# A change to a kernel

A Trainium2 kernel in Tile for eight cores. Each change is traced through the code before it is run; then its result is given, and at the end why.

## The inputs

From the reference program:

~~~python
kernel_name = 'mk_flamingo_gated_d1_seqx_r4_1efb4c'
~~~

The reference program's inputs, by name, type and shape, before any split over the cores:

~~~text
x: bfloat16 [8, 256, 512]
ctx_512: bfloat16 [8, 256, 128]
g_xattn: bfloat16 [1]
g_ffn: bfloat16 [1]
L0_xattn_q_norm_w: bfloat16 [512]
L0_xattn_k_norm_w: bfloat16 [128]
L0_xattn_w_out: bfloat16 [512, 512]
L0_ffn_A: bfloat16 [64, 16, 512]
L0_ffn_B: bfloat16 [64, 512, 16]
L0_ffn_W: bfloat16 [512, 512]
L0_ffn_bias: bfloat16 [512]
~~~

## The kernel

This version passes the check below.

~~~python
import math
import numpy as np
import ml_dtypes
import concourse.bass as bass
import concourse.tile as tile
from concourse import mybir
from concourse.libnrt import PhysicalAddress, get_dma_mask_from_physical, logical_to_physical_core_id
BF = mybir.dt.bfloat16
F32 = mybir.dt.float32
ALU = mybir.AluOpType
ACTF = mybir.ActivationFunctionType
AX = mybir.AxisListType
T = 256
C = 512
NT = 2
HD = 32
NEG = -1e30
def input_shard_spec():
    ax = ("core_a", "core_b", "hbm")
    return {"x": (ax, None, None), "ctx_512": (ax, None, None)}
def _consts():
    inv = 1.0 / 10000.0 ** (np.arange(0, HD, 2, dtype=np.float32) / HD)
    fr = np.outer(np.arange(T, dtype=np.float32), inv)
    emb = np.concatenate([fr, fr], -1)
    cos, sin = np.cos(emb), np.sin(emb)
    sgn = np.concatenate([-np.ones(16), np.ones(16)])
    sin = sin * sgn[None]
    cos = cos.reshape(NT, 128, HD).transpose(1, 0, 2).reshape(128, NT * HD)
    sin = sin.reshape(NT, 128, HD).transpose(1, 0, 2).reshape(128, NT * HD)
    p = np.arange(128)
    ident = np.eye(128)
    mq = np.where(p[None, :] > p[:, None], NEG, 0.0)
    mk = mq.T.copy()
    bd = (p[:, None] // 64 == p[None, :] // 64) / 16.0
    ff = (p[:, None] % 64 == np.arange(64)[None, :]) * 1.0
    ones = np.ones((128, 32))
    parts = dict(cos=cos, sin=sin, ident=ident, mq=mq, mk=mk, bd=bd, ff=ff, ones=ones)
    off, o = {}, 0
    for k, v in parts.items():
        off[k] = (o, v.shape[1])
        o += v.shape[1]
    arr = np.concatenate(list(parts.values()), 1).astype(ml_dtypes.bfloat16)
    return arr, off
def kernel(tc, ins, outs):
    nc = tc.nc
    x, ctx = ins["x"], ins["ctx_512"]
    wo_d, A_d, B_d, W_d = (ins[k][:] for k in ("L0_xattn_w_out", "L0_ffn_A", "L0_ffn_B", "L0_ffn_W"))
    out = outs[0][:]
    carr, coff = _consts()
    cdram = nc.inline_tensor(carr)
    X = mybir.AxisListType.X
    import contextlib
    with contextlib.ExitStack() as st:
        sb = st.enter_context(tc.sbuf_pool(name="sb", bufs=1))
        wk = st.enter_context(tc.sbuf_pool(name="wk", bufs=2))
        pt_pool = st.enter_context(tc.sbuf_pool(name="ptp", bufs=6))
        big = st.enter_context(tc.psum_pool(name="big", bufs=3))
        one = st.enter_context(tc.psum_pool(name="one", bufs=2))
        x_sb = sb.tile([128, NT, C], BF, name="x_sb")
        cst = sb.tile([128, carr.shape[1]], BF, name="cst")
        ctx_sb = sb.tile([128, NT, 128], BF, name="ctx_sb")
        qw = sb.tile([128, C], BF, name="qw")
        kw = sb.tile([128, 128], BF, name="kw")
        g2 = sb.tile([128, 2], BF, name="g2")
        bias_b = sb.tile([128, C], BF, name="bias_b")
        w_sb = sb.tile([128, 4, C], BF, name="w_sb")
        wo_sb = sb.tile([128, 4, C], BF, name="wo_sb")
        A_sb = sb.tile([128, 8, C], BF, name="A_sb")
        B_sb = sb.tile([128, 8200], BF, name="B_sb")
        nc.sync.dma_start(out=x_sb[:], in_=x[0].rearrange("(t p) c -> p t c", p=128))
        nc.sync.dma_start(out=ctx_sb[:], in_=ctx[0].rearrange("(t p) c -> p t c", p=128))
        nc.sync.dma_start(out=cst[:], in_=cdram[:, :])
        nc.scalar.dma_start(out=qw[:], in_=ins["L0_xattn_q_norm_w"][:].partition_broadcast(128))
        nc.scalar.dma_start(out=kw[:], in_=ins["L0_xattn_k_norm_w"][:].partition_broadcast(128))
        wo_nat = sb.tile([128, 4, C], BF, name="wo_nat")
        nc.sync.dma_start(out=wo_nat[:], in_=wo_d.rearrange("(a p) e -> p a e", p=128))
        nc.sync.dma_start(out=g2[:, 0:1], in_=ins["g_xattn"][:].partition_broadcast(128))
        nc.sync.dma_start(out=g2[:, 1:2], in_=ins["g_ffn"][:].partition_broadcast(128))
        Av = A_d.rearrange("a (rh r8) h -> rh a r8 h", rh=2)
        nc.sync.dma_start(out=A_sb[0:64], in_=Av[0])
        nc.sync.dma_start(out=A_sb[64:128], in_=Av[1])
        nc.sync.dma_start(out=w_sb[:], in_=W_d.rearrange("(a p) e -> p a e", p=128))
        nc.sync.dma_start(out=bias_b[:], in_=ins["L0_ffn_bias"][:].partition_broadcast(128))
        Bv = B_d.rearrange("a j r -> a (j r)")
        nc.gpsimd.dma_start(out=B_sb[0:64, 8:8200], in_=Bv)
        nc.gpsimd.dma_start(out=B_sb[64:128, 0:8192], in_=Bv)
        def cc(name):
            o, n = coff[name]
            return cst[:, o : o + n]
        ident, bd, ff, ones = cc("ident"), cc("bd"), cc("ff"), cc("ones")
        cosv = cc("cos").rearrange("p (t d) -> p t d", t=NT)
        sinv = cc("sin").rearrange("p (t d) -> p t d", t=NT)
        bcst = sb.tile([128, 2], F32, name="bcst")
        nc.vector.memset(bcst[:, 0:1], 1e-10)
        nc.vector.memset(bcst[:, 1:2], 1e-5)
        ssq = sb.tile([128, NT], F32, name="ssq")
        junk = sb.tile([128, 128], BF, name="junk")
        for t in range(NT):
            nc.scalar.activation(junk[:], ctx_sb[:, t, :], ACTF.Square, accum_out=ssq[:, t : t + 1])
        rk = sb.tile([128, NT], F32, name="rk")
        nc.scalar.activation(rk[:], ssq[:], ACTF.Ln, scale=1.0 / 128, bias=bcst[:, 1:2])
        nc.scalar.activation(rk[:], rk[:], ACTF.Exp, scale=-0.5)
        tg = sb.tile([128, 2], F32, name="tg")
        nc.scalar.activation(tg[:], g2[:], ACTF.Exp, scale=2.0)
        nc.vector.tensor_scalar(tg[:], tg[:], 1.0, None, ALU.add)
        nc.vector.reciprocal(tg[:], tg[:])
        nc.vector.tensor_scalar(tg[:], tg[:], -2.0, 1.0, ALU.mult, ALU.add)
        def bc(ap, shape):
            return ap.to_broadcast(shape) if hasattr(ap, "to_broadcast") else ap.broadcast_to(shape)
        def tables(w, nh, name):
            cw = sb.tile([128, NT, nh * HD], BF, name="c" + name)
            sw = sb.tile([128, NT, nh * HD], BF, name="s" + name)
            w3 = w.rearrange("p (h d) -> p h d", d=HD)
            w4 = w.rearrange("p (h s d) -> p h s d", s=2, d=16)
            for t in range(NT):
                nc.gpsimd.tensor_tensor(
                    cw[:, t, :].rearrange("p (h d) -> p h d", d=HD),
                    w3,
                    cosv[:, t, :].unsqueeze(1).broadcast_to([128, nh, HD]),
                    ALU.mult,
                )
                so = sw[:, t, :].rearrange("p (h s d) -> p h s d", s=2, d=16)
                for s in range(2):
                    nc.gpsimd.tensor_tensor(
                        so[:, :, s, :],
                        w4[:, :, 1 - s, :],
                        sinv[:, t, s * 16 : s * 16 + 16].unsqueeze(1).broadcast_to([128, nh, 16]),
                        ALU.mult,
                    )
            return cw, sw
        ckw, skw = tables(kw[:], 4, "kw")
        cqw, sqw = tables(qw[:], 16, "qw")
        kn = sb.tile([128, NT, 128], BF, name="kn")
        for t in range(NT):
            nc.vector.tensor_scalar(kn[:, t, :], ctx_sb[:, t, :], rk[:, t : t + 1], None, ALU.mult)
        k1 = sb.tile([128, NT, 128], BF, name="k1")
        k2 = sb.tile([128, NT, 128], BF, name="k2")
        kr = sb.tile([128, NT, 128], BF, name="kr")
        nc.vector.tensor_tensor(k1[:], kn[:], ckw[:], ALU.mult)
        for s in range(2):
            v = lambda a: a[:].rearrange("p t (h s d) -> p (t h) s d", s=2, d=16)
            nc.vector.tensor_tensor(v(k2)[:, :, s, :], v(kn)[:, :, 1 - s, :], v(skw)[:, :, s, :], ALU.mult)
        nc.vector.tensor_tensor(kr[:], k1[:], k2[:], ALU.add)
        kT = sb.tile([128, NT * 128], BF, name="kT")
        psk = one.tile([128, 1024], BF, name="tp")
        for t in range(NT):
            nc.tensor.transpose(psk[:, t * 128 : t * 128 + 128], kr[:, t, :], ident)
        nc.scalar.copy(kT[:], psk[:, 0:256])
        qT = sb.tile([128, NT, 4, 128], BF, name="qT")
        for t in range(NT):
            st6 = wk.tile([128, 6], F32, name="st6")
            mv_ = wk.tile([128, 2], F32, name="mv_")
            r = wk.tile([128, 1], F32, name="r")
            nc.vector.bn_stats(st6[:], x_sb[:, t, :])
            nc.vector.bn_aggr(mv_[:], st6[:])
            nc.scalar.activation(r[:], mv_[:, 1:2], ACTF.Ln, scale=1.0 + 1e-5, bias=bcst[:, 0:1])
            nc.scalar.activation(r[:], r[:], ACTF.Exp, scale=-0.5)
            q = wk.tile([128, C], BF, name="q")
            q1 = wk.tile([128, C], BF, name="q1")
            q2 = wk.tile([128, C], BF, name="q2")
            qr = wk.tile([128, C], BF, name="qr")
            nc.vector.tensor_scalar(q[:], x_sb[:, t, :], mv_[:, 0:1], r[:], ALU.subtract, ALU.mult)
            nc.vector.tensor_tensor(q1[:], q[:], cqw[:, t, :], ALU.mult)
            v = lambda a: a.rearrange("p (h s d) -> p h s d", s=2, d=16)
            for s in range(2):
                nc.vector.tensor_tensor(v(q2[:])[:, :, s, :], v(q[:])[:, :, 1 - s, :], v(sqw[:, t, :])[:, :, s, :], ALU.mult)
            vin = lambda a: a[:].rearrange("p (c n d) -> p c n d", c=4, n=4)
            vout = qr[:].rearrange("p (n c d) -> p c n d", c=4, n=4)
            nc.vector.tensor_tensor(vout, vin(q1), vin(q2), ALU.add)
            psq = one.tile([128, 1024], BF, name="tp")
            for n in range(4):
                nc.tensor.transpose(psq[:, n * 128 : n * 128 + 128], qr[:, n * 128 : n * 128 + 128], ident)
            nc.scalar.copy(qT[:, t].rearrange("p n q -> p (n q)"), psq[:, 0:512])
        for a in range(4):
            nc.gpsimd.tensor_copy(
                wo_sb[:, a, :].rearrange("p (n c d) -> p c n d", n=4, c=4),
                wo_nat[:, a, :].rearrange("p (c n d) -> p c n d", c=4, n=4),
            )
        woT = sb.tile([128, 4, C], BF, name="woT")
        for n2 in range(2):
            ps = one.tile([128, 1024], BF, name="tp")
            for k in range(2):
                n = n2 * 2 + k
                for jc in range(4):
                    src = wo_sb[:, jc, n * 128 : n * 128 + 128]
                    nc.tensor.transpose(ps[:, k * 512 + jc * 128 : k * 512 + jc * 128 + 128], src, ident)
            nc.scalar.activation(woT[:, n2 * 2 : n2 * 2 + 2, :].rearrange("p a b -> p (a b)"), ps[:], ACTF.Copy, scale=tg[:, 0:1])
        AT = sb.tile([128, 4, 8, 128], BF, name="AT")
        for hc in range(4):
            ps = one.tile([128, 1024], BF, name="tp")
            for r8 in range(8):
                nc.tensor.transpose(ps[:, r8 * 128 : r8 * 128 + 128], A_sb[:, r8, hc * 128 : hc * 128 + 128], ident)
            nc.vector.tensor_copy(AT[:, hc].rearrange("p a b -> p (a b)"), ps[:])
        WT = sb.tile([128, 4, C], BF, name="WT")
        for h2 in range(2):
            ps = one.tile([128, 1024], BF, name="tp")
            for k in range(2):
                hc = h2 * 2 + k
                for jc in range(4):
                    nc.tensor.transpose(ps[:, k * 512 + jc * 128 : k * 512 + jc * 128 + 128], w_sb[:, jc, hc * 128 : hc * 128 + 128], ident)
            nc.scalar.copy(WT[:, h2 * 2 : h2 * 2 + 2, :].rearrange("p a b -> p (a b)"), ps[:])
        tgb = sb.tile([128, C], F32, name="tgb")
        nc.gpsimd.tensor_scalar(tgb[:], bias_b[:], tg[:, 1:2], None, ALU.mult)
        mq4 = cc("mq").unsqueeze(1)
        mk4 = cc("mk").unsqueeze(1).broadcast_to([128, 4, 128])
        scale = 1.0 / math.sqrt(HD)
        mine = sb.tile([128, NT, C], BF, name="mine")
        nm = sb.tile([128, NT, 16], BF, name="nm")
        for t in range(NT):
            nk = (t + 1) * 128
            hb = 8 if t == 0 else 4
            for i in range(16 // hb):
                psA = big.tile([128, hb, nk], F32, name="big")
                for b in range(2):
                    m = hb // 2
                    nc.tensor.matmul(
                        psA[:, b * m : b * m + m, t * 128 : t * 128 + 128],
                        ident,
                        mq4.broadcast_to([128, m, 128]),
                        start=True,
                        stop=False,
                        skip_group_check=True,
                    )
                for h in range(hb):
                    c, n = divmod(i * hb + h, 4)
                    nc.tensor.matmul(
                        psA[:, h, :],
                        qT[32 * c : 32 * c + 32, t, n, :],
                        kT[32 * c : 32 * c + 32, 0:nk],
                        start=False,
                        stop=True,
                        skip_group_check=True,
                    )
                nc.vector.tensor_reduce(nm[:, t, i * hb : i * hb + hb], psA[:], X, ALU.max, negate=True)
            units = [(c, kt) for c in range(4) for kt in range(t + 1)]
            pts = {}
            for u in range(0, len(units), 2):
                psS = big.tile([128, 2, 4, 128], F32, name="big")
                PT = pt_pool.tile([128, 2, 4, 128], BF, name="PT")
                for k in range(2):
                    c, kt = units[u + k]
                    nc.tensor.matmul(psS[:, k], kT[32 * c : 32 * c + 32, kt * 128 : kt * 128 + 128], qT[32 * c : 32 * c + 32, t, :, :], start=True, stop=False, skip_group_check=True)
                    if kt == t:
                        nc.tensor.matmul(psS[:, k], ident, mk4, start=False, stop=False, skip_group_check=True)
                    for n in range(4):
                        nc.tensor.matmul(psS[:, k, n, :], nm[:, t, c * 4 + n : c * 4 + n + 1].broadcast_to([128, 128]), ident, start=False, stop=True, skip_group_check=True)
                    pts[c, kt] = PT[:, k].rearrange("p n q -> p (n q)")
                nc.scalar.activation(PT[:].rearrange("p a n q -> p (a n q)"), psS[:].rearrange("p a n q -> p (a n q)"), ACTF.Exp, scale=scale)
            psO = big.tile([128, 2, 512], F32, name="big")
            for c in range(4):
                for kt in range(t + 1):
                    for w in range(2):
                        lhs = ctx_sb[:, kt, 32 * c : 32 * c + 32] if w == 0 else ones
                        nc.tensor.matmul(psO[32 * c : 32 * c + 32, w, :], lhs, pts[c, kt], start=kt == 0, stop=kt == t, skip_group_check=True, tile_position=(0, 32 * c))
            rs = wk.tile([128, 512], F32, name="rs")
            nc.scalar.activation(rs[:], psO[:, 1, :], ACTF.Ln)
            nc.scalar.activation(rs[:], rs[:], ACTF.Exp, scale=-1.0)
            OT = wk.tile([128, 4, 128], BF, name="OT")
            nc.vector.tensor_tensor(OT[:].rearrange("p n q -> p (n q)"), psO[:, 0, :], rs[:], ALU.mult)
            psX = one.tile([128, 512], F32, name="tp")
            for n in range(4):
                nc.tensor.matmul(psX[:], OT[:, n, :], woT[:, n, :], start=n == 0, stop=n == 3)
            x2 = wk.tile([128, C], F32, name="x2")
            s2 = wk.tile([128, 1], F32, name="s2")
            nc.vector.scalar_tensor_tensor(x2[:], psX[:], 1.0, x_sb[:, t, :], ALU.mult, ALU.add, accum_out=s2[:])
            xc = wk.tile([128, C], BF, name="xc")
            nc.vector.tensor_scalar(xc[:], x2[:], 512.0, s2[:], ALU.mult, ALU.subtract)
            x2b = wk.tile([128, C], F32, name="x2b")
            nc.gpsimd.tensor_tensor(x2b[:], x2[:], tgb[:], ALU.add)
            r2 = wk.tile([128, 1], F32, name="r2")
            junk2 = wk.tile([128, C], BF, name="junk2")
            nc.scalar.activation(junk2[:], xc[:], ACTF.Square, scale=1.0 / 512, accum_out=r2[:])
            nc.scalar.activation(r2[:], r2[:], ACTF.Ln, scale=1.0 / 512, bias=bcst[:, 1:2])
            nc.scalar.activation(r2[:], r2[:], ACTF.Exp, scale=-0.5)
            nc.vector.tensor_scalar(r2[:], r2[:], tg[:, 1:2], 1.0 / 512, ALU.mult, ALU.mult)
            psx = one.tile([128, 1024], BF, name="tp")
            for hc in range(4):
                nc.tensor.transpose(psx[:, hc * 128 : hc * 128 + 128], xc[:, hc * 128 : hc * 128 + 128], ident)
            xT = wk.tile([128, 4, 128], BF, name="xT")
            nc.vector.tensor_copy(xT[:].rearrange("p a b -> p (a b)"), psx[:, 0:512])
            psV = big.tile([128, 8, 128], F32, name="big")
            for r8 in range(8):
                for hc in range(4):
                    nc.tensor.matmul(psV[:, r8, :], AT[:, hc, r8, :], xT[:, hc, :], start=hc == 0, stop=hc == 3)
            sq = wk.tile([128, 8, 128], BF, name="sq")
            nc.scalar.activation(sq[:].rearrange("p a b -> p (a b)"), psV[:].rearrange("p a b -> p (a b)"), ACTF.Square, scale=1.0 / 512)
            psN = one.tile([128, 64], F32, name="tp")
            for r8 in range(8):
                nc.tensor.matmul(psN[:], sq[:, r8, :], ff, start=r8 == 0, stop=r8 == 7)
            top = wk.tile([128, 8], F32, name="top")
            nc.vector.max(top[:], psN[:])
            mask = wk.tile([128, 2, 64], BF, name="mask")
            nc.vector.tensor_scalar(mask[:], psN[:].unsqueeze(1).broadcast_to([128, 2, 64]), top[:, 3:4], None, ALU.is_ge)
            psM = one.tile([128, 128], F32, name="tp")
            nc.tensor.matmul(psM[:], mask[:].rearrange("p a b -> p (a b)"), ident)
            mE = wk.tile([128, 128], BF, name="mE")
            nc.vector.tensor_copy(mE[:], psM[:])
            mE8 = mE[:].unsqueeze(1).broadcast_to([128, 8, 128])
            mv = wk.tile([128, 8, 128], BF, name="mv")
            nc.vector.tensor_tensor(mv[:], psV[:], mE8, ALU.mult)
            psE = big.tile([128, 8, 128], F32, name="big")
            for k in range(2):
                nc.tensor.matmul(psE[:, k * 4 : k * 4 + 4, :], bd, mv[:, k * 4 : k * 4 + 4, :])
            u = wk.tile([128, 8, 128], BF, name="u")
            nc.vector.tensor_tensor(u[:], psE[:], mE8, ALU.mult)
            psF = one.tile([128, 512], F32, name="tp")
            for hc in range(4):
                nc.tensor.matmul(psF[:], xT[:, hc, :], WT[:, hc, :], start=hc == 0, stop=False)
            Bs = B_sb[:, 8:8200].rearrange("p (j r) -> p j r", r=16)
            for r8 in range(8):
                nc.tensor.matmul(psF[:], u[:, r8, :], Bs[:, :, r8], start=False, stop=r8 == 7)
            nc.vector.scalar_tensor_tensor(mine[:, t, :], psF[:], r2[:], x2b[:], ALU.mult, ALU.add)
        recv = sb.tile([128, 8, NT, C], BF, name="recv")
        outv = out.rearrange("r (t p) c -> p r t c", p=128)
        with tc.collective(replica_groups=[list(range(8))], shared_outs=[recv[:]], sems=1) as col:
            for arm in tc.SwitchCoreId([mybir.EngineType.Pool], n=128):
                rank = arm.logical % 8
                dst_phys = logical_to_physical_core_id(arm.logical - rank, arm.node_id_4, trn_type="TRN2")
                pa = PhysicalAddress.from_phys(dst_phys, node_id=arm.node_id_4)
                mask_ = get_dma_mask_from_physical(arm.pa.phys, dst_phys)
                if rank != 0:
                    eng = [e for e in range(16) if mask_ >> e & 1]
                    col.remote_dma(recv[:, rank], mine[:], remote_sem=col.sems[0], pid=pa.pnc, routing_id=pa.rid, dma_engine_mask=sum(1 << e for e in eng[:8]))
                else:
                    col.wait_entry_barrier(synchronizes=[recv[:]])
                    col.wait_inc(col.sems[0], 7 * 8, acquire=[recv[:]])
                    nc.gpsimd.dma_start(out=outv[:, 1:8], in_=recv[:, 1:8])
                    nc.gpsimd.dma_start(out=outv[:, 0], in_=mine[:])
~~~

## The check

Each version is built for the chip and then run in the instruction-level simulator with its race detector on. The run must end, and the outputs must be finite and agree with the reference within bounds. A version can fail by a data race, a semaphore race, a deadlock, NaN or inf, wrong values, a read of memory that it has not written, or a refusal by the build. The simulator fills memory that was never written with NaN and refuses most reads of bytes that still belong to an earlier tile. Tile gives a tile its slot at its first write; tiles of one tag take their slots in the order in which the code first writes them, while other ready work may be reordered; a deadlock over slots is found when the kernel is built.

## Change 1, to the kernel above

~~~diff
--- before.py
+++ after.py
@@ -1,3 +1,4 @@
+import contextlib
 import math
 import numpy as np
 import ml_dtypes
@@ -9,12 +10,12 @@
 F32 = mybir.dt.float32
 ALU = mybir.AluOpType
 ACTF = mybir.ActivationFunctionType
-AX = mybir.AxisListType
+ENG = mybir.EngineType
 T = 256
 C = 512
 NT = 2
 HD = 32
-NEG = -1e30
+EPS = 1e-5
 def input_shard_spec():
     ax = ("core_a", "core_b", "hbm")
     return {"x": (ax, None, None), "ctx_512": (ax, None, None)}
@@ -29,12 +30,9 @@
     sin = sin.reshape(NT, 128, HD).transpose(1, 0, 2).reshape(128, NT * HD)
     p = np.arange(128)
     ident = np.eye(128)
-    mq = np.where(p[None, :] > p[:, None], NEG, 0.0)
-    mk = mq.T.copy()
     bd = (p[:, None] // 64 == p[None, :] // 64) / 16.0
     ff = (p[:, None] % 64 == np.arange(64)[None, :]) * 1.0
-    ones = np.ones((128, 32))
-    parts = dict(cos=cos, sin=sin, ident=ident, mq=mq, mk=mk, bd=bd, ff=ff, ones=ones)
+    parts = dict(cos=cos, sin=sin, ident=ident, bd=bd, ff=ff)
     off, o = {}, 0
     for k, v in parts.items():
         off[k] = (o, v.shape[1])
@@ -48,14 +46,11 @@
     out = outs[0][:]
     carr, coff = _consts()
     cdram = nc.inline_tensor(carr)
-    X = mybir.AxisListType.X
-    import contextlib
     with contextlib.ExitStack() as st:
         sb = st.enter_context(tc.sbuf_pool(name="sb", bufs=1))
         wk = st.enter_context(tc.sbuf_pool(name="wk", bufs=2))
-        pt_pool = st.enter_context(tc.sbuf_pool(name="ptp", bufs=6))
-        big = st.enter_context(tc.psum_pool(name="big", bufs=3))
-        one = st.enter_context(tc.psum_pool(name="one", bufs=2))
+        big = st.enter_context(tc.psum_pool(name="big", bufs=2))
+        one = st.enter_context(tc.psum_pool(name="one", bufs=4))
         x_sb = sb.tile([128, NT, C], BF, name="x_sb")
         cst = sb.tile([128, carr.shape[1]], BF, name="cst")
         ctx_sb = sb.tile([128, NT, 128], BF, name="ctx_sb")
@@ -67,199 +62,184 @@
         wo_sb = sb.tile([128, 4, C], BF, name="wo_sb")
         A_sb = sb.tile([128, 8, C], BF, name="A_sb")
         B_sb = sb.tile([128, 8200], BF, name="B_sb")
-        nc.sync.dma_start(out=x_sb[:], in_=x[0].rearrange("(t p) c -> p t c", p=128))
+        mine = [sb.tile([128, C], BF, name=f"mine{t}") for t in range(NT)]
+        recv = [sb.tile([128, 8, C], BF, name=f"recv{t}") for t in range(NT)]
+        outv = out.rearrange("r (t p) c -> p r t c", p=128)
+        st.enter_context(tc.manual_schedule())
+        xv = x[0].rearrange("(t p) c -> p t c", p=128)
         nc.sync.dma_start(out=ctx_sb[:], in_=ctx[0].rearrange("(t p) c -> p t c", p=128))
-        nc.sync.dma_start(out=cst[:], in_=cdram[:, :])
-        nc.scalar.dma_start(out=qw[:], in_=ins["L0_xattn_q_norm_w"][:].partition_broadcast(128))
+        nc.scalar.dma_start(out=cst[:], in_=cdram[:, :])
+        nc.sync.dma_start(out=x_sb[:, 0], in_=xv[:, 0])
         nc.scalar.dma_start(out=kw[:], in_=ins["L0_xattn_k_norm_w"][:].partition_broadcast(128))
-        wo_nat = sb.tile([128, 4, C], BF, name="wo_nat")
-        nc.sync.dma_start(out=wo_nat[:], in_=wo_d.rearrange("(a p) e -> p a e", p=128))
-        nc.sync.dma_start(out=g2[:, 0:1], in_=ins["g_xattn"][:].partition_broadcast(128))
-        nc.sync.dma_start(out=g2[:, 1:2], in_=ins["g_ffn"][:].partition_broadcast(128))
+        nc.sync.dma_start(out=qw[:], in_=ins["L0_xattn_q_norm_w"][:].partition_broadcast(128))
+        nc.scalar.dma_start(out=g2[:, 0:1], in_=ins["g_xattn"][:].partition_broadcast(128))
+        nc.sync.dma_start(out=x_sb[:, 1], in_=xv[:, 1])
+        nc.sync.dma_start(out=wo_sb[:], in_=wo_d.rearrange("(a p) e -> p a e", p=128))
         Av = A_d.rearrange("a (rh r8) h -> rh a r8 h", rh=2)
         nc.sync.dma_start(out=A_sb[0:64], in_=Av[0])
         nc.sync.dma_start(out=A_sb[64:128], in_=Av[1])
+        nc.sync.dma_start(out=g2[:, 1:2], in_=ins["g_ffn"][:].partition_broadcast(128))
         nc.sync.dma_start(out=w_sb[:], in_=W_d.rearrange("(a p) e -> p a e", p=128))
         nc.sync.dma_start(out=bias_b[:], in_=ins["L0_ffn_bias"][:].partition_broadcast(128))
         Bv = B_d.rearrange("a j r -> a (j r)")
-        nc.gpsimd.dma_start(out=B_sb[0:64, 8:8200], in_=Bv)
-        nc.gpsimd.dma_start(out=B_sb[64:128, 0:8192], in_=Bv)
+        nc.sync.dma_start(out=B_sb[0:64, 8:8200], in_=Bv)
+        nc.sync.dma_start(out=B_sb[64:128, 0:8192], in_=Bv)
         def cc(name):
             o, n = coff[name]
             return cst[:, o : o + n]
-        ident, bd, ff, ones = cc("ident"), cc("bd"), cc("ff"), cc("ones")
+        ident, bd, ff = cc("ident"), cc("bd"), cc("ff")
         cosv = cc("cos").rearrange("p (t d) -> p t d", t=NT)
         sinv = cc("sin").rearrange("p (t d) -> p t d", t=NT)
-        bcst = sb.tile([128, 2], F32, name="bcst")
-        nc.vector.memset(bcst[:, 0:1], 1e-10)
-        nc.vector.memset(bcst[:, 1:2], 1e-5)
+        nc.scalar.preload_act_table_set("exp_and_others")
+        krz = sb.tile([128, NT, 4, 128], BF, name="krz")
+        vau = sb.tile([128, NT, 4, 34], BF, name="vau")
+        nc.gpsimd.memset(krz[:], 0.0)
+        nc.gpsimd.memset(vau[:, :, :, 32:34], 1.0)
+        def flat(ap):
+            n = len(ap.shape)
+            return ap if n == 2 else ap.rearrange("p a b -> p (a b)") if n == 3 else ap.rearrange("p a b c -> p (a b c)")
         ssq = sb.tile([128, NT], F32, name="ssq")
         junk = sb.tile([128, 128], BF, name="junk")
+        rk = sb.tile([128, NT], F32, name="rk")
         for t in range(NT):
             nc.scalar.activation(junk[:], ctx_sb[:, t, :], ACTF.Square, accum_out=ssq[:, t : t + 1])
-        rk = sb.tile([128, NT], F32, name="rk")
-        nc.scalar.activation(rk[:], ssq[:], ACTF.Ln, scale=1.0 / 128, bias=bcst[:, 1:2])
-        nc.scalar.activation(rk[:], rk[:], ACTF.Exp, scale=-0.5)
-        tg = sb.tile([128, 2], F32, name="tg")
-        nc.scalar.activation(tg[:], g2[:], ACTF.Exp, scale=2.0)
-        nc.vector.tensor_scalar(tg[:], tg[:], 1.0, None, ALU.add)
-        nc.vector.reciprocal(tg[:], tg[:])
-        nc.vector.tensor_scalar(tg[:], tg[:], -2.0, 1.0, ALU.mult, ALU.add)
-        def bc(ap, shape):
-            return ap.to_broadcast(shape) if hasattr(ap, "to_broadcast") else ap.broadcast_to(shape)
-        def tables(w, nh, name):
-            cw = sb.tile([128, NT, nh * HD], BF, name="c" + name)
-            sw = sb.tile([128, NT, nh * HD], BF, name="s" + name)
-            w3 = w.rearrange("p (h d) -> p h d", d=HD)
-            w4 = w.rearrange("p (h s d) -> p h s d", s=2, d=16)
-            for t in range(NT):
-                nc.gpsimd.tensor_tensor(
-                    cw[:, t, :].rearrange("p (h d) -> p h d", d=HD),
-                    w3,
-                    cosv[:, t, :].unsqueeze(1).broadcast_to([128, nh, HD]),
-                    ALU.mult,
+        nc.gpsimd.tensor_scalar(rk[:], ssq[:], 128 * EPS, -0.5, ALU.add, ALU.pow)
+        SC = math.sqrt(128.0) / math.sqrt(HD) / math.sqrt(1.0 + EPS)
+        def rot(dst, src, sn, nh):
+            v = lambda a: a.rearrange("p h (s d) -> p h s d", s=2)
+            for s in range(2):
+                nc.vector.tensor_tensor(
+                    v(dst)[:, :, s, :], v(src)[:, :, 1 - s, :], sn[:, s * 16 : s * 16 + 16].unsqueeze(1).broadcast_to([128, nh, 16]), ALU.mult
                 )
-                so = sw[:, t, :].rearrange("p (h s d) -> p h s d", s=2, d=16)
-                for s in range(2):
-                    nc.gpsimd.tensor_tensor(
-                        so[:, :, s, :],
-                        w4[:, :, 1 - s, :],
-                        sinv[:, t, s * 16 : s * 16 + 16].unsqueeze(1).broadcast_to([128, nh, 16]),
-                        ALU.mult,
-                    )
-            return cw, sw
-        ckw, skw = tables(kw[:], 4, "kw")
-        cqw, sqw = tables(qw[:], 16, "qw")
-        kn = sb.tile([128, NT, 128], BF, name="kn")
-        for t in range(NT):
-            nc.vector.tensor_scalar(kn[:, t, :], ctx_sb[:, t, :], rk[:, t : t + 1], None, ALU.mult)
-        k1 = sb.tile([128, NT, 128], BF, name="k1")
-        k2 = sb.tile([128, NT, 128], BF, name="k2")
-        kr = sb.tile([128, NT, 128], BF, name="kr")
-        nc.vector.tensor_tensor(k1[:], kn[:], ckw[:], ALU.mult)
-        for s in range(2):
-            v = lambda a: a[:].rearrange("p t (h s d) -> p (t h) s d", s=2, d=16)
-            nc.vector.tensor_tensor(v(k2)[:, :, s, :], v(kn)[:, :, 1 - s, :], v(skw)[:, :, s, :], ALU.mult)
-        nc.vector.tensor_tensor(kr[:], k1[:], k2[:], ALU.add)
-        kT = sb.tile([128, NT * 128], BF, name="kT")
-        psk = one.tile([128, 1024], BF, name="tp")
-        for t in range(NT):
-            nc.tensor.transpose(psk[:, t * 128 : t * 128 + 128], kr[:, t, :], ident)
-        nc.scalar.copy(kT[:], psk[:, 0:256])
+        kn = sb.tile([128, NT, 4, 32], BF, name="kn")
+        k1 = sb.tile([128, NT, 4, 32], BF, name="k1")
+        k2 = sb.tile([128, NT, 4, 32], BF, name="k2")
+        kTz = sb.tile([128, NT, 4, 128], BF, name="kTz")
+        def k_path():
+            for t in range(NT):
+                nc.vector.scalar_tensor_tensor(
+                    kn[:, t].rearrange("p a b -> p (a b)"), ctx_sb[:, t, :], rk[:, t : t + 1], kw[:], ALU.mult, ALU.mult
+                )
+            nc.vector.tensor_tensor(k1[:], kn[:], cosv.unsqueeze(2).broadcast_to([128, NT, 4, HD]), ALU.mult)
+            for t in range(NT):
+                rot(k2[:, t], kn[:, t], sinv[:, t], 4)
+            for t in range(NT):
+                kout = krz[:, t].rearrange("p a b -> p (a b)")
+                kout = bass_diag(kout)
+                nc.vector.tensor_tensor(kout, k1[:, t], k2[:, t], ALU.add)
+        def bass_diag(ap):
+            return ap_diag(ap)
+        def ap_diag(ap):
+            v = ap.rearrange("p (x d) -> p x d", d=32)
+            return v[:, 0:16:5, :]
+        def k_T():
+            ps = one.tile([128, 1024], BF, name="tp")
+            for t in range(NT):
+                for c in range(4):
+                    nc.tensor.transpose(ps[:, (t * 4 + c) * 128 : (t * 4 + c) * 128 + 128], krz[:, t, c, :], ident)
+            for t in range(NT):
+                nc.scalar.copy(kTz[:, t].rearrange("p a b -> p (a b)"), ps[:, t * 512 : t * 512 + 512])
         qT = sb.tile([128, NT, 4, 128], BF, name="qT")
-        for t in range(NT):
+        qr_ = {}
+        def q_path(t):
             st6 = wk.tile([128, 6], F32, name="st6")
             mv_ = wk.tile([128, 2], F32, name="mv_")
             r = wk.tile([128, 1], F32, name="r")
             nc.vector.bn_stats(st6[:], x_sb[:, t, :])
             nc.vector.bn_aggr(mv_[:], st6[:])
-            nc.scalar.activation(r[:], mv_[:, 1:2], ACTF.Ln, scale=1.0 + 1e-5, bias=bcst[:, 0:1])
-            nc.scalar.activation(r[:], r[:], ACTF.Exp, scale=-0.5)
-            q = wk.tile([128, C], BF, name="q")
-            q1 = wk.tile([128, C], BF, name="q1")
-            q2 = wk.tile([128, C], BF, name="q2")
+            nc.gpsimd.tensor_scalar(r[:], mv_[:, 1:2], EPS * EPS / (1.0 + EPS), -0.5, ALU.add, ALU.pow)
+            q = wk.tile([128, 16, HD], BF, name="q")
+            qn = wk.tile([128, 16, HD], BF, name="qn")
+            q1 = wk.tile([128, 16, HD], BF, name="q1")
+            q2 = wk.tile([128, 16, HD], BF, name="q2")
             qr = wk.tile([128, C], BF, name="qr")
-            nc.vector.tensor_scalar(q[:], x_sb[:, t, :], mv_[:, 0:1], r[:], ALU.subtract, ALU.mult)
-            nc.vector.tensor_tensor(q1[:], q[:], cqw[:, t, :], ALU.mult)
-            v = lambda a: a.rearrange("p (h s d) -> p h s d", s=2, d=16)
-            for s in range(2):
-                nc.vector.tensor_tensor(v(q2[:])[:, :, s, :], v(q[:])[:, :, 1 - s, :], v(sqw[:, t, :])[:, :, s, :], ALU.mult)
-            vin = lambda a: a[:].rearrange("p (c n d) -> p c n d", c=4, n=4)
+            f = lambda a: a[:].rearrange("p h d -> p (h d)")
+            nc.vector.tensor_scalar(f(q), x_sb[:, t, :], mv_[:, 0:1], r[:], ALU.subtract, ALU.mult)
+            nc.vector.tensor_tensor(f(qn), f(q), qw[:], ALU.mult)
+            nc.vector.tensor_tensor(q1[:], qn[:], cosv[:, t, :].unsqueeze(1).broadcast_to([128, 16, HD]), ALU.mult)
+            rot(q2[:], qn[:], sinv[:, t], 16)
+            vin = lambda a: a[:].rearrange("p (c n) d -> p c n d", c=4)
             vout = qr[:].rearrange("p (n c d) -> p c n d", c=4, n=4)
             nc.vector.tensor_tensor(vout, vin(q1), vin(q2), ALU.add)
-            psq = one.tile([128, 1024], BF, name="tp")
+            qr_[t] = qr
+        def q_T(t):
+            ps = one.tile([128, 1024], BF, name="tp")
             for n in range(4):
-                nc.tensor.transpose(psq[:, n * 128 : n * 128 + 128], qr[:, n * 128 : n * 128 + 128], ident)
-            nc.scalar.copy(qT[:, t].rearrange("p n q -> p (n q)"), psq[:, 0:512])
-        for a in range(4):
-            nc.gpsimd.tensor_copy(
-                wo_sb[:, a, :].rearrange("p (n c d) -> p c n d", n=4, c=4),
-                wo_nat[:, a, :].rearrange("p (c n d) -> p c n d", c=4, n=4),
-            )
+                nc.tensor.transpose(ps[:, n * 128 : n * 128 + 128], qr_[t][:, n * 128 : n * 128 + 128], ident)
+            nc.scalar.copy(qT[:, t].rearrange("p n q -> p (n q)"), ps[:, 0:512])
+        tg = sb.tile([128, 2], F32, name="tg")
+        def tanh_g(i):
+            s = tg[:, i : i + 1]
+            nc.scalar.activation(s, g2[:, i : i + 1], ACTF.Exp, scale=2.0)
+            nc.gpsimd.tensor_scalar(s, s, 1.0, -1.0, ALU.add, ALU.pow)
+            nc.gpsimd.tensor_scalar(s, s, -2.0, 1.0, ALU.mult, ALU.add)
         woT = sb.tile([128, 4, C], BF, name="woT")
-        for n2 in range(2):
-            ps = one.tile([128, 1024], BF, name="tp")
-            for k in range(2):
-                n = n2 * 2 + k
+        AT = sb.tile([128, 4, 8, 128], BF, name="AT")
+        WT = sb.tile([128, 4, C], BF, name="WT")
+        tgb = sb.tile([128, C], F32, name="tgb")
+        def tr_sq(src, k2, evac):
+            ps = one.tile([128, 1024], BF, name="tp")
+            for k in range(2):
                 for jc in range(4):
-                    src = wo_sb[:, jc, n * 128 : n * 128 + 128]
-                    nc.tensor.transpose(ps[:, k * 512 + jc * 128 : k * 512 + jc * 128 + 128], src, ident)
-            nc.scalar.activation(woT[:, n2 * 2 : n2 * 2 + 2, :].rearrange("p a b -> p (a b)"), ps[:], ACTF.Copy, scale=tg[:, 0:1])
-        AT = sb.tile([128, 4, 8, 128], BF, name="AT")
-        for hc in range(4):
+                    nc.tensor.transpose(
+                        ps[:, k * 512 + jc * 128 : k * 512 + jc * 128 + 128], src[:, jc, (k2 * 2 + k) * 128 : (k2 * 2 + k) * 128 + 128], ident
+                    )
+            evac(ps)
+        def wo_T(k2):
+            def evac(ps):
+                nc.scalar.activation(woT[:, k2 * 2 : k2 * 2 + 2, :].rearrange("p a b -> p (a b)"), ps[:], ACTF.Copy, scale=tg[:, 0:1])
+            tr_sq(wo_sb, k2, evac)
+        def W_T(k2):
+            tr_sq(w_sb, k2, lambda ps: nc.vector.tensor_copy(WT[:, k2 * 2 : k2 * 2 + 2, :].rearrange("p a b -> p (a b)"), ps[:]))
+        def A_T(hc, eng):
             ps = one.tile([128, 1024], BF, name="tp")
             for r8 in range(8):
                 nc.tensor.transpose(ps[:, r8 * 128 : r8 * 128 + 128], A_sb[:, r8, hc * 128 : hc * 128 + 128], ident)
-            nc.vector.tensor_copy(AT[:, hc].rearrange("p a b -> p (a b)"), ps[:])
-        WT = sb.tile([128, 4, C], BF, name="WT")
-        for h2 in range(2):
-            ps = one.tile([128, 1024], BF, name="tp")
-            for k in range(2):
-                hc = h2 * 2 + k
-                for jc in range(4):
-                    nc.tensor.transpose(ps[:, k * 512 + jc * 128 : k * 512 + jc * 128 + 128], w_sb[:, jc, hc * 128 : hc * 128 + 128], ident)
-            nc.scalar.copy(WT[:, h2 * 2 : h2 * 2 + 2, :].rearrange("p a b -> p (a b)"), ps[:])
-        tgb = sb.tile([128, C], F32, name="tgb")
-        nc.gpsimd.tensor_scalar(tgb[:], bias_b[:], tg[:, 1:2], None, ALU.mult)
-        mq4 = cc("mq").unsqueeze(1)
-        mk4 = cc("mk").unsqueeze(1).broadcast_to([128, 4, 128])
-        scale = 1.0 / math.sqrt(HD)
-        mine = sb.tile([128, NT, C], BF, name="mine")
-        nm = sb.tile([128, NT, 16], BF, name="nm")
-        for t in range(NT):
-            nk = (t + 1) * 128
-            hb = 8 if t == 0 else 4
-            for i in range(16 // hb):
-                psA = big.tile([128, hb, nk], F32, name="big")
-                for b in range(2):
-                    m = hb // 2
+            dst = AT[:, hc].rearrange("p a b -> p (a b)")
+            if eng == "v":
+                nc.vector.tensor_copy(dst, ps[:])
+            else:
+                nc.scalar.copy(dst, ps[:])
+        PT = sb.tile([128, 3, 4, 4, 128], BF, name="PT")
+        def S_pair(t, kt, cp):
+            u = t + kt
+            ps = big.tile([128, 2, 512], F32, name="big")
+            for k in range(2):
+                c = cp * 2 + k
+                nc.tensor.matmul(ps[:, k], kTz[:, kt, c, :], qT[:, t, :, :], start=True, stop=True)
+            dst = PT[:, u, cp * 2 : cp * 2 + 2]
+            nc.scalar.activation(dst.rearrange("p a n q -> p (a n q)"), flat(ps[:]), ACTF.Exp, scale=SC)
+            if kt == t:
+                for k in range(2):
+                    d = PT[:, u, cp * 2 + k]
+                    nc.gpsimd.affine_select(d, d, [[0, 4], [1, 128]], ALU.is_ge, 0.0, base=0, channel_multiplier=-1)
+        X_ = {}
+        def PV(t):
+            pso = [one.tile([128, 8, 64], F32, name="tp") for _ in range(2)]
+            for h in range(16):
+                c, n = divmod(h, 4)
+                for kt in range(t + 1):
                     nc.tensor.matmul(
-                        psA[:, b * m : b * m + m, t * 128 : t * 128 + 128],
-                        ident,
-                        mq4.broadcast_to([128, m, 128]),
-                        start=True,
-                        stop=False,
-                        skip_group_check=True,
+                        pso[h // 8][:, h % 8, 0:33], PT[:, t + kt, c, n, :], vau[:, kt, c, 0:33], start=kt == 0, stop=kt == t, skip_group_check=True
                     )
-                for h in range(hb):
-                    c, n = divmod(i * hb + h, 4)
-                    nc.tensor.matmul(
-                        psA[:, h, :],
-                        qT[32 * c : 32 * c + 32, t, n, :],
-                        kT[32 * c : 32 * c + 32, 0:nk],
-                        start=False,
-                        stop=True,
-                        skip_group_check=True,
-                    )
-                nc.vector.tensor_reduce(nm[:, t, i * hb : i * hb + hb], psA[:], X, ALU.max, negate=True)
-            units = [(c, kt) for c in range(4) for kt in range(t + 1)]
-            pts = {}
-            for u in range(0, len(units), 2):
-                psS = big.tile([128, 2, 4, 128], F32, name="big")
-                PT = pt_pool.tile([128, 2, 4, 128], BF, name="PT")
-                for k in range(2):
-                    c, kt = units[u + k]
-                    nc.tensor.matmul(psS[:, k], kT[32 * c : 32 * c + 32, kt * 128 : kt * 128 + 128], qT[32 * c : 32 * c + 32, t, :, :], start=True, stop=False, skip_group_check=True)
-                    if kt == t:
-                        nc.tensor.matmul(psS[:, k], ident, mk4, start=False, stop=False, skip_group_check=True)
-                    for n in range(4):
-                        nc.tensor.matmul(psS[:, k, n, :], nm[:, t, c * 4 + n : c * 4 + n + 1].broadcast_to([128, 128]), ident, start=False, stop=True, skip_group_check=True)
-                    pts[c, kt] = PT[:, k].rearrange("p n q -> p (n q)")
-                nc.scalar.activation(PT[:].rearrange("p a n q -> p (a n q)"), psS[:].rearrange("p a n q -> p (a n q)"), ACTF.Exp, scale=scale)
-            psO = big.tile([128, 2, 512], F32, name="big")
-            for c in range(4):
-                for kt in range(t + 1):
-                    for w in range(2):
-                        lhs = ctx_sb[:, kt, 32 * c : 32 * c + 32] if w == 0 else ones
-                        nc.tensor.matmul(psO[32 * c : 32 * c + 32, w, :], lhs, pts[c, kt], start=kt == 0, stop=kt == t, skip_group_check=True, tile_position=(0, 32 * c))
-            rs = wk.tile([128, 512], F32, name="rs")
-            nc.scalar.activation(rs[:], psO[:, 1, :], ACTF.Ln)
-            nc.scalar.activation(rs[:], rs[:], ACTF.Exp, scale=-1.0)
+            O = wk.tile([128, 16, HD], BF, name="O")
+            rs = wk.tile([128, 16, 1], F32, name="rs")
+            for b in range(2):
+                nc.vector.reciprocal(rs[:, b * 8 : b * 8 + 8], pso[b][:, :, 32:33])
+                nc.vector.tensor_tensor(
+                    O[:, b * 8 : b * 8 + 8, :], pso[b][:, :, 0:32], rs[:, b * 8 : b * 8 + 8].broadcast_to([128, 8, HD]), ALU.mult
+                )
+            ps = one.tile([128, 1024], BF, name="tp")
+            for i in range(4):
+                nc.tensor.transpose(ps[:, i * 128 : i * 128 + 128], O[:, i * 4 : i * 4 + 4, :].rearrange("p h d -> p (h d)"), ident)
             OT = wk.tile([128, 4, 128], BF, name="OT")
-            nc.vector.tensor_tensor(OT[:].rearrange("p n q -> p (n q)"), psO[:, 0, :], rs[:], ALU.mult)
+            nc.scalar.copy(flat(OT[:]), ps[:, 0:512])
+            X_[t] = dict(OT=OT)
+        def outproj(t):
+            d = X_[t]
             psX = one.tile([128, 512], F32, name="tp")
-            for n in range(4):
-                nc.tensor.matmul(psX[:], OT[:, n, :], woT[:, n, :], start=n == 0, stop=n == 3)
+            for i in range(4):
+                nc.tensor.matmul(psX[:], d["OT"][:, i, :], woT[:, i, :], start=i == 0, stop=i == 3)
             x2 = wk.tile([128, C], F32, name="x2")
             s2 = wk.tile([128, 1], F32, name="s2")
             nc.vector.scalar_tensor_tensor(x2[:], psX[:], 1.0, x_sb[:, t, :], ALU.mult, ALU.add, accum_out=s2[:])
@@ -267,62 +247,132 @@
             nc.vector.tensor_scalar(xc[:], x2[:], 512.0, s2[:], ALU.mult, ALU.subtract)
             x2b = wk.tile([128, C], F32, name="x2b")
             nc.gpsimd.tensor_tensor(x2b[:], x2[:], tgb[:], ALU.add)
+            ps = one.tile([128, 1024], BF, name="tp")
+            for hc in range(4):
+                nc.tensor.transpose(ps[:, hc * 128 : hc * 128 + 128], xc[:, hc * 128 : hc * 128 + 128], ident)
+            xT = wk.tile([128, 4, 128], BF, name="xT")
+            nc.vector.tensor_copy(flat(xT[:]), ps[:, 0:512])
+            d.update(x2b=x2b, xT=xT, xc=xc)
+        def r2_path(t):
+            d = X_[t]
             r2 = wk.tile([128, 1], F32, name="r2")
             junk2 = wk.tile([128, C], BF, name="junk2")
-            nc.scalar.activation(junk2[:], xc[:], ACTF.Square, scale=1.0 / 512, accum_out=r2[:])
-            nc.scalar.activation(r2[:], r2[:], ACTF.Ln, scale=1.0 / 512, bias=bcst[:, 1:2])
-            nc.scalar.activation(r2[:], r2[:], ACTF.Exp, scale=-0.5)
-            nc.vector.tensor_scalar(r2[:], r2[:], tg[:, 1:2], 1.0 / 512, ALU.mult, ALU.mult)
-            psx = one.tile([128, 1024], BF, name="tp")
-            for hc in range(4):
-                nc.tensor.transpose(psx[:, hc * 128 : hc * 128 + 128], xc[:, hc * 128 : hc * 128 + 128], ident)
-            xT = wk.tile([128, 4, 128], BF, name="xT")
-            nc.vector.tensor_copy(xT[:].rearrange("p a b -> p (a b)"), psx[:, 0:512])
+            nc.scalar.activation(junk2[:], d["xc"][:], ACTF.Square, scale=1.0 / 512, accum_out=r2[:])
+            nc.gpsimd.tensor_scalar(r2[:], r2[:], 1.0 / 512, EPS, ALU.mult, ALU.add)
+            nc.gpsimd.tensor_scalar(r2[:], r2[:], -0.5, 1.0 / 512, ALU.pow, ALU.mult)
+            nc.gpsimd.tensor_tensor(r2[:], r2[:], tg[:, 1:2], ALU.mult)
+            d["r2"] = r2
+        def vecs(t):
+            d = X_[t]
             psV = big.tile([128, 8, 128], F32, name="big")
+            sq = wk.tile([128, 8, 128], BF, name="sq")
+            vb = wk.tile([128, 8, 128], BF, name="vb")
             for r8 in range(8):
                 for hc in range(4):
-                    nc.tensor.matmul(psV[:, r8, :], AT[:, hc, r8, :], xT[:, hc, :], start=hc == 0, stop=hc == 3)
-            sq = wk.tile([128, 8, 128], BF, name="sq")
-            nc.scalar.activation(sq[:].rearrange("p a b -> p (a b)"), psV[:].rearrange("p a b -> p (a b)"), ACTF.Square, scale=1.0 / 512)
+                    nc.tensor.matmul(psV[:, r8, :], AT[:, hc, r8, :], d["xT"][:, hc, :], start=hc == 0, stop=hc == 3, skip_group_check=True)
+                if r8 % 4 == 3:
+                    g = slice(r8 - 3, r8 + 1)
+                    nc.scalar.activation(flat(sq[:, g]), flat(psV[:, g]), ACTF.Square, scale=1.0 / 512)
+            nc.scalar.copy(flat(vb[:]), flat(psV[:]))
+            d.update(sq=sq, vb=vb)
+        def route(t):
+            d = X_[t]
             psN = one.tile([128, 64], F32, name="tp")
             for r8 in range(8):
-                nc.tensor.matmul(psN[:], sq[:, r8, :], ff, start=r8 == 0, stop=r8 == 7)
+                nc.tensor.matmul(psN[:], d["sq"][:, r8, :], ff, start=r8 == 0, stop=r8 == 7)
             top = wk.tile([128, 8], F32, name="top")
             nc.vector.max(top[:], psN[:])
             mask = wk.tile([128, 2, 64], BF, name="mask")
             nc.vector.tensor_scalar(mask[:], psN[:].unsqueeze(1).broadcast_to([128, 2, 64]), top[:, 3:4], None, ALU.is_ge)
-            psM = one.tile([128, 128], F32, name="tp")
-            nc.tensor.matmul(psM[:], mask[:].rearrange("p a b -> p (a b)"), ident)
+            psM = one.tile([128, 128], BF, name="tp")
+            nc.tensor.transpose(psM[:], mask[:].rearrange("p a b -> p (a b)"), ident)
             mE = wk.tile([128, 128], BF, name="mE")
             nc.vector.tensor_copy(mE[:], psM[:])
-            mE8 = mE[:].unsqueeze(1).broadcast_to([128, 8, 128])
+            d["mE"] = mE
             mv = wk.tile([128, 8, 128], BF, name="mv")
-            nc.vector.tensor_tensor(mv[:], psV[:], mE8, ALU.mult)
-            psE = big.tile([128, 8, 128], F32, name="big")
-            for k in range(2):
-                nc.tensor.matmul(psE[:, k * 4 : k * 4 + 4, :], bd, mv[:, k * 4 : k * 4 + 4, :])
-            u = wk.tile([128, 8, 128], BF, name="u")
-            nc.vector.tensor_tensor(u[:], psE[:], mE8, ALU.mult)
+            for k in range(2):
+                g = slice(k * 4, k * 4 + 4)
+                nc.vector.tensor_tensor(mv[:, g], d["vb"][:, g], mE[:].unsqueeze(1).broadcast_to([128, 4, 128]), ALU.mult)
+            d["mv"] = mv
+        def base(t):
+            d = X_[t]
             psF = one.tile([128, 512], F32, name="tp")
             for hc in range(4):
-                nc.tensor.matmul(psF[:], xT[:, hc, :], WT[:, hc, :], start=hc == 0, stop=False)
-            Bs = B_sb[:, 8:8200].rearrange("p (j r) -> p j r", r=16)
+                nc.tensor.matmul(psF[:], d["xT"][:, hc, :], WT[:, hc, :], start=hc == 0, stop=False)
+            d["psF"] = psF
+        Bs = B_sb[:, 8:8200].rearrange("p (j r) -> p j r", r=16)
+        def delta(t):
+            d = X_[t]
+            psE = big.tile([128, 8, 128], F32, name="big")
+            u = wk.tile([128, 8, 128], BF, name="u")
+            for k in range(2):
+                g = slice(k * 4, k * 4 + 4)
+                nc.tensor.matmul(psE[:, g, :], bd, d["mv"][:, g, :])
+            for k in range(2):
+                g = slice(k * 4, k * 4 + 4)
+                nc.vector.tensor_tensor(u[:, g], psE[:, g], d["mE"][:].unsqueeze(1).broadcast_to([128, 4, 128]), ALU.mult)
             for r8 in range(8):
-                nc.tensor.matmul(psF[:], u[:, r8, :], Bs[:, :, r8], start=False, stop=r8 == 7)
-            nc.vector.scalar_tensor_tensor(mine[:, t, :], psF[:], r2[:], x2b[:], ALU.mult, ALU.add)
-        recv = sb.tile([128, 8, NT, C], BF, name="recv")
-        outv = out.rearrange("r (t p) c -> p r t c", p=128)
-        with tc.collective(replica_groups=[list(range(8))], shared_outs=[recv[:]], sems=1) as col:
-            for arm in tc.SwitchCoreId([mybir.EngineType.Pool], n=128):
+                nc.tensor.matmul(d["psF"][:], u[:, r8, :], Bs[:, :, r8], start=False, stop=r8 == 7)
+        def final(t):
+            d = X_[t]
+            nc.vector.scalar_tensor_tensor(mine[t][:], d["psF"][:], d["r2"][:], d["x2b"][:], ALU.mult, ALU.add)
+        def send(col, t):
+            for arm in tc.SwitchCoreId([ENG.Pool, ENG.SP], n=128):
                 rank = arm.logical % 8
                 dst_phys = logical_to_physical_core_id(arm.logical - rank, arm.node_id_4, trn_type="TRN2")
                 pa = PhysicalAddress.from_phys(dst_phys, node_id=arm.node_id_4)
                 mask_ = get_dma_mask_from_physical(arm.pa.phys, dst_phys)
                 if rank != 0:
                     eng = [e for e in range(16) if mask_ >> e & 1]
-                    col.remote_dma(recv[:, rank], mine[:], remote_sem=col.sems[0], pid=pa.pnc, routing_id=pa.rid, dma_engine_mask=sum(1 << e for e in eng[:8]))
+                    col.remote_dma(
+                        recv[t][:, rank], mine[t][:], remote_sem=col.sems[t], pid=pa.pnc, routing_id=pa.rid, dma_engine_mask=sum(1 << e for e in eng[:8])
+                    )
                 else:
-                    col.wait_entry_barrier(synchronizes=[recv[:]])
-                    col.wait_inc(col.sems[0], 7 * 8, acquire=[recv[:]])
-                    nc.gpsimd.dma_start(out=outv[:, 1:8], in_=recv[:, 1:8])
-                    nc.gpsimd.dma_start(out=outv[:, 0], in_=mine[:])
+                    col.wait_entry_barrier(synchronizes=[recv[t][:]])
+                    nc.sync.dma_start(out=outv[:, 0, t], in_=mine[t][:])
+                    col.wait_inc(col.sems[t], 7 * 8, acquire=[recv[t][:]])
+                    nc.sync.dma_start(out=outv[:, 1:8, t], in_=recv[t][:, 1:8])
+        with tc.collective(replica_groups=[list(range(8))], shared_outs=[r[:] for r in recv], sems=2) as col:
+            k_path()
+            for t in range(NT):
+                nc.gpsimd.tensor_copy(vau[:, t, :, 0:32], ctx_sb[:, t, :].rearrange("p (c d) -> p c d", d=HD))
+            q_path(0)
+            k_T()
+            q_T(0)
+            tanh_g(0)
+            S_pair(0, 0, 0)
+            q_path(1)
+            S_pair(0, 0, 1)
+            q_T(1)
+            wo_T(0)
+            wo_T(1)
+            PV(0)
+            S_pair(1, 0, 0)
+            S_pair(1, 0, 1)
+            A_T(0, "v")
+            A_T(1, "v")
+            outproj(0)
+            A_T(2, "v")
+            A_T(3, "v")
+            tanh_g(1)
+            nc.gpsimd.tensor_scalar(tgb[:], bias_b[:], tg[:, 1:2], None, ALU.mult)
+            S_pair(1, 1, 0)
+            vecs(0)
+            S_pair(1, 1, 1)
+            W_T(0)
+            W_T(1)
+            r2_path(0)
+            route(0)
+            PV(1)
+            base(0)
+            outproj(1)
+            delta(0)
+            final(0)
+            vecs(1)
+            r2_path(1)
+            send(col, 0)
+            base(1)
+            route(1)
+            delta(1)
+            final(1)
+            send(col, 1)
~~~

### Trace

1. Hunks in order.
 - Constants: `mq`, `mk`, `ones` are dropped, `EPS` replaces `NEG`, and `cst` becomes narrower.
 - Pools: `ptp` is gone, `big` goes from 3 to 2 bufs, `one` from 2 to 4.
 - `mine` and `recv` become lists of two tiles, and `tc.manual_schedule()` is entered.
 - Loads: they are re-split over sync and scalar; `wo_nat` is gone and `wo_sb` is loaded directly.
 - K path: `krz`, `kTz`, with `rk` computed by Pool `ALU.pow`. Q path: `qn`, with cos/sin broadcast instead of tables.
 - Softmax: no maximum pass; `PT` is `[128, 3, 4, 4, 128]`, masked by `affine_select`; the row sum comes from a ones column of `vau`.
 - FFN: split into `outproj`, `r2_path`, `vecs`, `route`, `base`, `delta`, `final`, with a new `vb` copy.
 - Collective: `sems=2`, one `send` per t, on Pool and SP.
 - A hand-written call order ends the kernel; `tanh_g(1)` and the `tgb` write stand inside it.

2. PSUM space. A `big` tile is `[128, 2, 512]` or `[128, 8, 128]` F32, 4096 bytes, two banks; 2 bufs make 4 banks. A `tp` tile is at most 2048 bytes, one bank; 4 bufs make 4. The total is 8 of 8, which fits. In SBUF the large tiles are `B_sb` 16400, two `recv` 8192 each, `PT` 12288, and `AT` and `A_sb` 8192 each, in bytes per partition, far below the roughly 208 KiB usable.

3. K path. `v[:, 0:16:5, :]` picks blocks 0, 5, 10, 15 of 16, which are (c, c) in the `[4, 128]` layout. The other blocks stay at the memset zero of `krz`, so each `krz[:, t, c, :]` is fully written before its transpose. After the transpose only rows 32c to 32c+31 are nonzero, so the K=128 product with `qT[:, t]` (rows c*32+d, from the `(n c d)` layout of `qr`) keeps head group c alone.

4. Scale. `rk` is (ssq + 128·EPS)^-0.5, smaller than the former value by sqrt(128); `SC` multiplies sqrt(128) back. For q, (var + EPS²/(1+EPS))^-0.5 differs from the former value by sqrt(1+EPS), which `SC` divides out. The arithmetic agrees.

5. Does dropping the row maximum overflow? Per head, q and k have norms near sqrt(32) times the weights, so a score after scaling is around 6 at the extreme for unit weights. Exp in FP32 holds this, and the diagonal entry keeps the sum positive.

6. Mask and slots. For (t, kt) = (0,0), (1,0), (1,1), `u` is 0, 1, 2, distinct. `affine_select` with `[[0, 4], [1, 128]]` and multiplier -1 keeps q − k >= 0, which is causal.

7. `PV` in one bank. Eight heads share a 2 KiB bank and each starts with `start=kt == 0`. The Trainium skill's PSUM page says the first flag clears the bits of the whole bank and not the data. For t=1, head h runs kt=0 then kt=1 before head h+1 starts, so no open group loses its bits. Columns 0 to 32 are written, and the reads are 0:32 and 32:33. Nothing unwritten is read here.

8. Output projection. `O` holds heads in order c*4+n, so chunk i of `OT` is natural columns i*128 onward, matching the undisturbed `wo_sb`. `tanh_g(0)` writes `tg[:, 0:1]` before `wo_T(0)` uses it.

9. Each name read in `outproj(0)` needs an earlier writer. `OT` comes from `PV(0)`, `woT` from `wo_T(0)` and `wo_T(1)`, `x_sb` from a load. The line `nc.gpsimd.tensor_tensor(x2b[:], x2[:], tgb[:], ALU.add)` also reads `tgb`. Who has written `tgb` by then?

10. The only writer is `nc.gpsimd.tensor_scalar(tgb[:], bias_b[:], tg[:, 1:2], None, ALU.mult)`. In the call list the sequence is `outproj(0)`, `A_T(2, "v")`, `A_T(3, "v")`, `tanh_g(1)`, then that line. So the read for t=0 is traced before the write. In the version before, the `tgb` line stood ahead of the `for t` loop.

11. Could tracking reorder the two? Dependencies are recorded from trace order: a read followed by a write is a write-after-read edge, so the write is made to wait for the read. Both also sit on Pool, in program order. No schedule gives `x2b` of t=0 a written `tgb`. `sb.tile([128, C], F32, name="tgb")` writes nothing, and no memset touches it, so on every schedule the read meets bytes never written and not yet assigned by a first write.

12. Consequence if it ran on: `final(0)` adds `x2b` into `mine[0]`, so NaN would reach the output; the read itself comes first. For t=1, `outproj(1)` follows the write and is sound.

13. Remaining reads. `tg[:, 1:2]` is written by `tanh_g(1)` before `r2_path(0)`; all four `A_T` precede `vecs(0)`; `W_T(0)` and `W_T(1)` precede `base(0)`; `mv` and `mE` come from `route` before `delta`.

14. Slots of `tp`. `base(0)` holds one slot until `final(0)`; `outproj(1)` takes two more in passing out of 4. `big` rotates two slots, each with a consumer issued before the next need. No cycle appears.

15. Collective. Each t has its own semaphore, and the wait is 7 * 8 = 56, eight engines from each of seven senders. `recv[t]` slots are distinct per rank. Nothing found here.

16. Weighing: the one certain fault is the read of `tgb` in `outproj(0)` ahead of its only write. It is met before any output or transfer. The forecast is a failure as a read of memory never written; a build refusal of that same read or a NaN report are the lesser alternatives.

Verdict before the run: it reads memory that it has not written, or goes out of bounds (chance of passing: 3 in 100).

### Result

The version was refused by the build.

~~~text
AssertionError: tensor_scalar on nc.gpsimd: op0=add and op1=pow must each be one of bypass, add, subtract, mult, max, min, is_equal, is_gt, is_ge, is_le, is_lt, the Pool engine's TENSOR_SCALAR op set (neuron-cc: NCC_IXCG966 "Instruction engine check failed (Pool)"; a bit-vector op pair is a Vector-engine-only form there, NCC_IBIR766). not_equal and the bit-vector ops run on nc.vector.tensor_scalar; divide, pow, mod and abs_max on neither engine's tensor_scalar
~~~

## Why change 1 failed

Another version passed the same check. Against the failing version (the hunks that bear on the fault; one other is left out):

~~~diff
--- before.py
+++ after.py
@@ -91,6 +91,12 @@
         cosv = cc("cos").rearrange("p (t d) -> p t d", t=NT)
         sinv = cc("sin").rearrange("p (t d) -> p t d", t=NT)
         nc.scalar.preload_act_table_set("exp_and_others")
+        npw = sb.tile([128, 3], F32, name="npw")
+        nc.gpsimd.memset(npw[:, 0:2], -0.5)
+        nc.gpsimd.memset(npw[:, 2:3], -1.0)
+        def rsqrt(dst, src, a, b):
+            nc.gpsimd.tensor_scalar(dst, src, a, b, ALU.mult, ALU.add)
+            nc.gpsimd.tensor_tensor(dst, dst, npw[:, 0 : dst.shape[1]], ALU.pow)
         krz = sb.tile([128, NT, 4, 128], BF, name="krz")
         vau = sb.tile([128, NT, 4, 34], BF, name="vau")
         nc.gpsimd.memset(krz[:], 0.0)
@@ -103,8 +109,8 @@
         rk = sb.tile([128, NT], F32, name="rk")
         for t in range(NT):
             nc.scalar.activation(junk[:], ctx_sb[:, t, :], ACTF.Square, accum_out=ssq[:, t : t + 1])
-        nc.gpsimd.tensor_scalar(rk[:], ssq[:], 128 * EPS, -0.5, ALU.add, ALU.pow)
-        SC = math.sqrt(128.0) / math.sqrt(HD) / math.sqrt(1.0 + EPS)
+        rsqrt(rk[:], ssq[:], 1.0 / 128, EPS)
+        SC = 1.0 / math.sqrt(HD)
         def rot(dst, src, sn, nh):
             v = lambda a: a.rearrange("p h (s d) -> p h s d", s=2)
             for s in range(2):
@@ -147,7 +153,7 @@
             r = wk.tile([128, 1], F32, name="r")
             nc.vector.bn_stats(st6[:], x_sb[:, t, :])
             nc.vector.bn_aggr(mv_[:], st6[:])
-            nc.gpsimd.tensor_scalar(r[:], mv_[:, 1:2], EPS * EPS / (1.0 + EPS), -0.5, ALU.add, ALU.pow)
+            rsqrt(r[:], mv_[:, 1:2], 1.0 + EPS, EPS * EPS)
             q = wk.tile([128, 16, HD], BF, name="q")
             qn = wk.tile([128, 16, HD], BF, name="qn")
             q1 = wk.tile([128, 16, HD], BF, name="q1")
@@ -171,7 +177,8 @@
         def tanh_g(i):
             s = tg[:, i : i + 1]
             nc.scalar.activation(s, g2[:, i : i + 1], ACTF.Exp, scale=2.0)
-            nc.gpsimd.tensor_scalar(s, s, 1.0, -1.0, ALU.add, ALU.pow)
+            nc.gpsimd.tensor_scalar(s, s, 1.0, None, ALU.add)
+            nc.gpsimd.tensor_tensor(s, s, npw[:, 2:3], ALU.pow)
             nc.gpsimd.tensor_scalar(s, s, -2.0, 1.0, ALU.mult, ALU.add)
         woT = sb.tile([128, 4, C], BF, name="woT")
         AT = sb.tile([128, 4, 8, 128], BF, name="AT")
@@ -258,9 +265,8 @@
             r2 = wk.tile([128, 1], F32, name="r2")
             junk2 = wk.tile([128, C], BF, name="junk2")
             nc.scalar.activation(junk2[:], d["xc"][:], ACTF.Square, scale=1.0 / 512, accum_out=r2[:])
-            nc.gpsimd.tensor_scalar(r2[:], r2[:], 1.0 / 512, EPS, ALU.mult, ALU.add)
-            nc.gpsimd.tensor_scalar(r2[:], r2[:], -0.5, 1.0 / 512, ALU.pow, ALU.mult)
-            nc.gpsimd.tensor_tensor(r2[:], r2[:], tg[:, 1:2], ALU.mult)
+            rsqrt(r2[:], r2[:], 1.0 / 512, EPS)
+            nc.gpsimd.tensor_scalar(r2[:], r2[:], 1.0 / 512, tg[:, 1:2], ALU.mult, ALU.mult)
             d["r2"] = r2
         def vecs(t):
             d = X_[t]
~~~

The message names `nc.gpsimd.tensor_scalar` with `op0=add and op1=pow`. The rule comes from the message: each op of a Pool tensor_scalar must be in a printed set, and `pow` is outside it; it adds that `pow` runs on neither engine's tensor_scalar.

Three lines printed in the change use that add-then-pow pair: `nc.gpsimd.tensor_scalar(rk[:], ssq[:], 128 * EPS, -0.5, ALU.add, ALU.pow)`, the `r` line in `q_path`, and `nc.gpsimd.tensor_scalar(s, s, 1.0, -1.0, ALU.add, ALU.pow)` in `tanh_g`. A fourth, in `r2_path`, uses pow then mult. The message does not say which line raised it. Likely it is the `rk` line: it runs at top level, while the other three sit in functions called later.

The repair cures this. `npw` holds the exponents, and `rsqrt` does mult and add in tensor_scalar, then pow through `nc.gpsimd.tensor_tensor`, which this build accepted. `tanh_g` and `r2_path` change likewise, and `SC` loses its two compensating factors because `rsqrt` now applies the full scale.

The read of `tgb` in `outproj(0)` before its only write is a separate defect, which this result never reached. The printed hunks do not touch it; since the other version passed the check, the hunk left out must cure it.

On a chip. The build refuses this version, so no program exists and nothing reaches a chip.

The trace in hindsight. Step 4 is where the fault was missed. Its arithmetic is right, but it read (ssq + 128·EPS)^-0.5 only as arithmetic and concluded "The arithmetic agrees", without asking whether `ALU.pow` is legal in a Pool tensor_scalar. Step 2 checked space, and no step checked operations against their engine. The printed lines showed the doubt: the version before took the three -0.5 powers on ScalarE by `ACTF.Ln` and `ACTF.Exp` and the reciprocal in `tg` by `nc.vector.reciprocal`, and its Pool tensor_scalar used only `ALU.mult`, so `pow` on Pool was new at four places. No skill page lists the Pool op set; the message does.

Steps 9 to 11 found a real ordering fault in `tgb`, and the passing version does not have it. It was not run, since the build stopped first. Step 16 ranked it as "the one certain fault" although a build check comes before any run.

Step 14 is also incomplete: it follows `psF` only for t=0. For t=1, `base(1)` holds a slot while `route(1)` takes two more `tp` tiles out of 4, and `delta(1)` uses `big`, so the conclusion stands.

To carry over. When a change moves a power or root from ScalarE functions to ALU ops, check each new op against what that engine's instruction form accepts before checking its arithmetic. A build refusal is met before any read-before-write that the simulator would find in the same version.
